# A change to a kernel

A Trainium2 kernel in Tile for eight cores. Each change is traced through the code before it is run; then its result is given, and at the end why.

## The inputs

From the reference program:

~~~python
kernel_name = 'mk_xattn_ffn_d1_seqx_r4_750c02'
~~~

The reference program's inputs, by name, type and shape, before any split over the cores:

~~~text
x: bfloat16 [16, 128, 512]
ctx_2048: bfloat16 [16, 128, 512]
L0_xattn_w_in: bfloat16 [384, 128]
L0_xattn_b_in: bfloat16 [384]
L0_xattn_w_out: bfloat16 [128, 128]
L0_xattn_b_out: bfloat16 [128]
L0_xattn_w_ct: bfloat16 [128, 128]
L0_xattn_b_ct: bfloat16 [128]
L0_ffn_Wr: bfloat16 [16, 512]
L0_ffn_bias: bfloat16 [16]
L0_ffn_Wg: bfloat16 [16, 512, 256]
L0_ffn_Wu: bfloat16 [16, 512, 256]
L0_ffn_Wd: bfloat16 [16, 256, 512]
L0_ffn_sWg: bfloat16 [512, 256]
L0_ffn_sWu: bfloat16 [512, 256]
L0_ffn_sWd: bfloat16 [256, 512]
~~~

## The kernel

This version passes the check below. Lines that stand in the diff are not repeated here, as marked.

~~~python
import numpy as np
import ml_dtypes
import concourse.bass as bass
from concourse import mybir
import concourse.replica_groups as rg
BF = mybir.dt.bfloat16
FP16 = mybir.dt.float16
I32 = mybir.dt.int32
F32 = mybir.dt.float32
U32 = mybir.dt.uint32
AF = mybir.ActivationFunctionType
ALU = mybir.AluOpType
AX = mybir.AxisListType
# ... lines 14 to 19 stand in the diff
    c = np.zeros((128, 512), np.float32)
    c[:, 0:128] = np.eye(128)
    p = np.arange(128) % 64
    k = np.arange(64)
    c[:, 128:192] = k[None, :] >= p[:, None]
    c[:, 192:256] = k[None, :] <= p[:, None]
    c[:, 256:272] = np.arange(16)[None, :]
    c[:, 272:400] = np.triu(np.ones((128, 128)), 1)
    return c.astype(ml_dtypes.bfloat16)
def kernel(tc, ins, outs):
    nc = tc.nc
    out = outs[0]
    x_d, ctx_d = ins["x"], ins["ctx_2048"]
    PS = bass.MemoryType.PSUM
    with (
        tc.tile_pool(name="sb", bufs=1) as sb,
        tc.tile_pool(name="wk", bufs=2) as wk,
        tc.tile_pool(name="ps", bufs=1, space=PS) as ps,
    ):
        def big():
            return ps.tile([128, 2, 512], F32, name="big", tag="big", bufs=2)
        def acc():
            return ps.tile([128, 2, 512], F32, name="acc", tag="acc", bufs=1)
        def gen(shape=(128, 512), dt=F32):
            return ps.tile(list(shape), dt, name="gen", tag="gen", bufs=2)
        nc.scalar.preload_act_table_set("natural_log_exp_and_others")
        x = sb.tile([128, 2, 512], BF, name="x")
        nc.sync.dma_start(out=x[:, 0], in_=x_d[0])
# ... lines 48 to 55 stand in the diff
        for n, o, l in (("L0_xattn_b_out", 384, 128), ("L0_xattn_b_ct", 512, 128), ("L0_ffn_bias", 640, 16)):
            nc.sync.dma_start(out=rows[:, o:o + l], in_=ins[n].rearrange("(o n) -> o n", o=1))
        wout = sb.tile([128, 128], BF, name="wout")
        nc.sync.dma_start(out=wout[:], in_=ins["L0_xattn_w_out"][:, :])
        wct = sb.tile([128, 128], BF, name="wct")
        nc.sync.dma_start(out=wct[:], in_=ins["L0_xattn_w_ct"][:, :])
        wr = sb.tile([16, 512], BF, name="wr")
        nc.sync.dma_start(out=wr[:], in_=ins["L0_ffn_Wr"][:, :])
        ctx = sb.tile([128, 2, 512], BF, name="ctx")
        nc.sync.dma_start(out=ctx[:], in_=ctx_d.rearrange("b e t -> e b t"))
        wg = sb.tile([128, NE + 1, 4, 256], BF, name="wg")
        wu = sb.tile([128, NE + 1, 4, 256], BF, name="wu")
        wd = sb.tile([128, NE + 1, 2, 512], BF, name="wd")
        for s in range(NE + 1):
            g_d = ins["L0_ffn_sWg"][:, :] if s == 0 else ins["L0_ffn_Wg"][s - 1]
            u_d = ins["L0_ffn_sWu"][:, :] if s == 0 else ins["L0_ffn_Wu"][s - 1]
            d_d = ins["L0_ffn_sWd"][:, :] if s == 0 else ins["L0_ffn_Wd"][s - 1]
            nc.sync.dma_start(out=wg[:, s], in_=g_d.rearrange("(c p) i -> p c i", p=128))
            nc.sync.dma_start(out=wu[:, s], in_=u_d.rearrange("(c p) i -> p c i", p=128))
            nc.sync.dma_start(out=wd[:, s], in_=d_d.rearrange("(c p) h -> p c h", p=128))
        ident = cst[:, 0:128]
        tri = cst[:, 128:256].rearrange("p (a c) -> p a c", a=2)
        iota16 = cst[:, 256:272]
        pre_m = cst[:, 272:400]
        iota = sb.tile([128, 512], FP16, name="iota")
        nc.sync.dma_start(out=iota[:], in_=nc.inline_tensor(np.tile(np.arange(512, dtype=np.float16), (128, 1)), name="iota_blob")[:, :])
        ones = sb.tile([128, 128], BF, name="ones")
# ... lines 83 to 98 stand in the diff
            nc.gpsimd.memset(t[:, 0:64], 0.0)
            nc.gpsimd.memset(t[:, 576:640], 0.0)
        vt = [sb.tile([128, 8, 4, 34], BF, name=f"v{b}") for b in range(2)]
        for b in range(2):
            nc.gpsimd.memset(vt[b][:], 0.0)
            for a in range(2):
                nc.gpsimd.memset(vt[b][64 * a:64 * a + 64, :, :, 17 * a + 16:17 * a + 17], 1.0)
        wop = sb.tile([128, 4, 2, 16], BF, name="wop")
        nc.gpsimd.tensor_copy(wop[:], wout[:].rearrange("o (a i d) -> o i a d", a=2, i=4))
        bvp = sb.tile([1, 128], BF, name="bvp")
# ... lines 109 to 115 stand in the diff
        hot = sb.tile([128, 512], BF, name="hot")
        nc.vector.memset(hot[:], 0.0)
        hones = sb.tile([1, 512], BF, name="hones")
        nc.vector.memset(hones[:], 1.0)
        wt = acc()
        def warm(n):
# ... lines 122 to 142 stand in the diff
            if k == 0:
                tp = pb[0] = gen((128, 128), BF)
                nc.tensor.transpose(tp[:], wop[:].rearrange("o i a d -> o (i a d)"), ident)
            elif k == 1:
                nc.vector.tensor_copy(woT[:], pb[0][:])
            elif k == 2:
                cp = pb[1] = gen((128, 8))
                nc.tensor.matmul(cp[:, 4:5], lhsT=bvp[:], rhs=one, start=True, stop=True)
                nc.tensor.matmul(cp[:, 5:6], lhsT=rows[:, 512:640], rhs=one, start=True, stop=True)
            elif k == 3:
                nc.vector.tensor_copy(cols[:, 4:6], pb[1][:, 4:6])
                nc.vector.tensor_copy(bvb[:], cols[:, 4:5])
            elif k == 4:
                cp2 = pb[2] = gen((1, 128))
                nc.tensor.matmul(cp2[:], lhsT=bvb[:], rhs=woT[:], start=True, stop=False)
                nc.tensor.matmul(cp2[:], lhsT=one, rhs=rows[:, 384:512], start=False, stop=True)
            elif k == 5:
                nc.vector.tensor_copy(brow[:], pb[2][:])
            elif k == 6:
                tpr = pb[3] = gen((128, 4, 16), BF)
                for c in range(4):
                    nc.tensor.transpose(tpr[:, c], wr[:, c * 128:(c + 1) * 128], ident[0:16, 0:16])
            else:
                nc.vector.tensor_copy(wrT[:], pb[3][:])
        def ln_stats(src):
            st = wk.tile([128, 6], F32, name="st", tag="st")
            nc.vector.bn_stats(st[:], src)
            return st
        def ln_rs(st):
            mv = wk.tile([128, 2], F32, name="mv", tag="mv")
            nc.vector.bn_aggr(mv[:], st[:])
            ln = wk.tile([128, 1], F32, name="ln", tag="ln")
            nc.scalar.activation(ln[:], mv[:, 1:2], AF.Ln, bias=eps[:])
            rs = wk.tile([128, 1], F32, name="rs", tag="rs")
            nc.scalar.activation(rs[:], ln[:], AF.Exp, scale=-0.5)
            return mv, rs
        def ln_apply(src, dst, mr):
            nc.vector.tensor_scalar(dst, src, mr[0][:, 0:1], mr[1][:], op0=ALU.subtract, op1=ALU.mult)
        x1 = sb.tile([128, 2, 512], F32, name="x1")
        xn2 = sb.tile([128, 2, 512], BF, name="xn2")
# ... lines 183 to 209 stand in the diff
                for j in range(4):
                    nc.tensor.matmul(pv[:, j * 128:j * 128 + 128], lhsT=xp[b][:, 64 + j * 128:192 + j * 128], rhs=wv[:], start=True, stop=True)
            else:
                for j in range(5):
                    c0, c1 = (64 if j == 0 else 0), (64 if j == 4 else 128)
                    nc.tensor.matmul(pv[:, j * 128 - 64 + c0:j * 128 - 64 + c1], lhsT=xp[b][:, j * 128:128 + j * 128], rhs=wv[:, c0:c1], start=True, stop=True)
            return pv
        def v_cp(b, g, pv):
            pvv = pv[:].rearrange("p (j a h d) -> p j a h d", j=4, a=2, h=4)
            for a in range(2):
                k = a if g == 0 else 1 - a
                nc.vector.tensor_copy(vt[b][64 * a:64 * a + 64, k::2, :, 17 * a:17 * a + 16], pvv[64 * a:64 * a + 64, :, k])
        scs, es, os_ = {}, {}, {}
        def S(u):
            b, p, j = u // 8, u % 2, (u // 2) % 4
# ... lines 225 to 238 stand in the diff
            ev = e[:].rearrange("p l (s c) -> p l s c", s=3)[:, :, 0::2, :]
            nc.vector.tensor_tensor(ev, ev, tri.unsqueeze(1).to_broadcast([128, 4, 2, 64]), op=ALU.mult)
        def oview(b):
            return os_[b][:, :, 0:272].rearrange("p i (j z c) -> p i j z c", j=4, z=2)
        def AV(u):
            b, p, j = u // 8, u % 2, (u // 2) % 4
            if u % 8 == 0:
                os_[b] = acc()
            ov = oview(b)
            first = j == 0
            for cs in (((0, j, 64, 0, 128), (1, j, 0, 0, 128)), ((0, j - 1, 0, 64, 64), (1, j + 1, 128, 0, 64))):
                for z in range(2):
                    for l, q, c0, m0, m in cs:
                        if not 0 <= q < 4:
# ... lines 253 to 259 stand in the diff
                        first = False
        def heat(b, p):
            nc.tensor.matmul(os_[b][:, p, 272:512], lhsT=hot[:, 0:128], rhs=hot[:, 0:240], start=False, stop=False, skip_group_check=True)
        def tail(b):
            t = {}
            t["on"] = wk.tile([128, 4, 2, 4, 16], BF, name="on", tag="on")
            t["rec"] = wk.tile([128, 2, 16, 1], F32, name="rec", tag="rec")
            t["oT"] = wk.tile([128, 512], BF, name="oT", tag="oT")
            t["y"] = wk.tile([128, 512], BF, name="y", tag="y")
            t["st"] = wk.tile([128, 2, 6], F32, name="st2", tag="st2")
            def norm(g):
                ov = os_[b][:, :, 0:272].rearrange("p i (g c) -> p i g c", c=17)[:, :, 8 * g:8 * g + 8, :]
                rec = t["rec"][:, :, 8 * g:8 * g + 8]
                nc.vector.reciprocal(rec, ov[:, :, :, 16:17])
                for k in range(2):
                    nc.vector.tensor_tensor(t["on"][:, 2 * g + k], ov[:, :, 4 * k:4 * k + 4, 0:16], rec[:, :, 4 * k:4 * k + 4].to_broadcast([128, 2, 4, 16]), op=ALU.mult)
            def trans_mm(h0, h1):
                tp = gen((128, 512), BF)
                for k in range(2 * h0, 2 * h1):
                    nc.tensor.transpose(tp[:, k * 128:(k + 1) * 128], t["on"][:, k].rearrange("p i g d -> p (i g d)"), ident)
                t["tp", h0] = tp
            def trans_cp(h0, h1):
                nc.scalar.copy(t["oT"][:, 256 * h0:256 * h1], t["tp", h0][:, 256 * h0:256 * h1])
            def wo_mm(h0, h1):
                c = slice(256 * h0, 256 * h1)
                t["po", h0] = gen()
                nc.tensor.matmul(t["po", h0][:, c], lhsT=woT[:], rhs=t["oT"][:, c], start=True, stop=False)
                nc.tensor.matmul(t["po", h0][:, c], lhsT=brow[:], rhs=hones[0:1, 0:256 * (h1 - h0)], start=False, stop=True)
            def wo_cp(h0, h1):
                c = slice(256 * h0, 256 * h1)
                nc.vector.scalar_tensor_tensor(t["y"][:, c], t["po", h0][:, c], 0.0, ctx[:, b, c], op0=ALU.max, op1=ALU.mult)
            def wc_mm(h0, h1):
                c = slice(256 * h0, 256 * h1)
                t["pc", h0] = gen()
                nc.tensor.matmul(t["pc", h0][:, c], lhsT=wct[:], rhs=t["y"][:, c], start=True, stop=True)
            def wc_cp(h0, h1):
                c = slice(256 * h0, 256 * h1)
                nc.vector.scalar_tensor_tensor(x1[:, b, c], t["pc", h0][:, c], cols[:, 5:6], x[:, b, c], op0=ALU.add, op1=ALU.add)
                for g in range(h0, h1):
                    nc.vector.bn_stats(t["st"][:, g], x1[:, b, 256 * g:256 * g + 256])
            def ln2a():
                t["mr"] = ln_rs(t["st"])
            def ln2b():
                for g in range(2):
                    ln_apply(x1[:, b, g * 256:g * 256 + 256], xn2[:, b, g * 256:g * 256 + 256], t["mr"])
            def xt_mm():
                tp = t["xt"] = gen((128, 4, 128), BF)
                for c in range(4):
                    nc.tensor.transpose(tp[:, c], xn2[:, b, c * 128:(c + 1) * 128], ident)
            def xt_cp():
                nc.scalar.copy(xT[:, 0:2, b * 128:(b + 1) * 128], t["xt"][:, 0:2])
                nc.vector.tensor_copy(xT[:, 2:4, b * 128:(b + 1) * 128], t["xt"][:, 2:4])
            def lg_mm():
                pl = t["pl"] = gen((128, 16))
                for c in range(4):
                    nc.tensor.matmul(pl[:], lhsT=xT[:, c, b * 128:(b + 1) * 128], rhs=wrT[:, c], start=(c == 0), stop=False)
# ... lines 316 to 350 stand in the diff
                if b == 1:
                    nc.tensor.matmul(sp[:], lhsT=ones[:], rhs=Mh[:, 0], start=False, stop=False)
                nc.tensor.matmul(sp[:], lhsT=ones[:], rhs=Gh[:, 0], start=False, stop=False)
# ... lines 354 to 402 stand in the diff
            for g in range(2):
                at(pre, 9, T0["norm"], g)
            at(pe, 9, T0["trans_mm"], 0, 2)
            at(post, 10, T0["trans_cp"], 0, 2)
            at(pe, 10, T0["wo_mm"], 0, 2)
            at(post, 11, T0["wo_cp"], 0, 2)
            at(pe, 11, T0["wc_mm"], 0, 2)
            at(post, 12, T0["wc_cp"], 0, 2)
            at(post, 13, T0["ln2a"])
            at(post, 14, T0["ln2b"])
            at(pe, 14, T0["xt_mm"])
            at(post, 15, T0["xt_cp"])
            at(pe, 15, T0["lg_mm"])
            at(post, 15, T1["norm"], 0)
            at(pe, 15, T1["trans_mm"], 0, 1)
            def go(d, u):
# ... lines 419 to 496 stand in the diff
                for k in range(2):
                    e = 2 * q + k
                    r = nc.tensor.value_load(orow[0:1, 0, e:e + 1], min_val=0, max_val=512)
                    for gm, (w, m) in enumerate(((wg, 0), (wg, 1), (wu, 0), (wu, 1))):
                        for c in range(4):
                            nc.tensor.matmul(gu[:, k, gm * CAP:(gm + 1) * CAP], lhsT=w[:, e + 1, c, m * 128:(m + 1) * 128], rhs=xg[:, c, bass.ds(r, CAP)], start=(c == 0), stop=(c == 3))
                a_ = wk.tile([128, 2, 2 * CAP], BF, name="a_", tag="a_")
                nc.scalar.activation(a_[:], gu[:, :, 0:2 * CAP], AF.Silu)
                h_ = hs[q] = wk.tile([128, 2, 2, CAP], BF, name="h_", tag="h_")
                nc.vector.tensor_tensor(h_[:].rearrange("p k m t -> p k (m t)"), a_[:], gu[:, :, 2 * CAP:4 * CAP], op=ALU.mult)
            def dn(q):
                for k in range(2):
                    e = 2 * q + k
                    yp = gen((128, 4, CAP))
                    for c in range(4):
                        for m in range(2):
                            nc.tensor.matmul(yp[:, c], lhsT=wd[:, e + 1, m, c * 128:(c + 1) * 128], rhs=hs[q][:, k, m], start=(m == 0), stop=(m == 1))
                    r = nc.vector.value_load(orow[0:1, 0, e:e + 1], min_val=0, max_val=512)
                    nc.vector.tensor_copy(yT[:, :, bass.ds(r, CAP)], yp[:])
# ... lines 516 to 530 stand in the diff
                tp = gen((128, 512), BF)
                for k in range(4):
                    nc.tensor.transpose(tp[:, k * 128:(k + 1) * 128], yT[:, k, c * 128:(c + 1) * 128], ident)
                y_ = wk.tile([128, 512], BF, name="y_", tag="y_", bufs=4)
                if c % 2:
                    nc.vector.tensor_copy(y_[:], tp[:])
                else:
                    nc.scalar.copy(y_[:], tp[:])
                hs["y", c] = y_
            for b in range(2):
                for c in range(4):
                    nc.tensor.matmul(fo[:, b], lhsT=SwT[:, c, b * 128:(b + 1) * 128], rhs=hs["y", c][:], start=False, stop=(c == 3))
        res = sb.tile([128, 2, 512], BF, name="res")
        for b in range(2):
            nc.vector.tensor_tensor(res[:, b], fo[:, b], x1[:, b], op=ALU.add)
        every = sb.tile([128, 8, 2, 512], BF, name="every")
        pid = nc.sync.partition_id()
        with tc.collective(replica_groups=[list(range(8))], shared_outs=[every[:]], sems=2) as cc:
            for arm in tc.SwitchCoreId(n=128, engines=[ET.Pool]):
                rank = arm.logical % 8
                dst = rg.PhysicalAddress.from_phys(rg.logical_to_physical_core_id(arm.logical - rank))
                mask = rg.get_dma_mask_from_physical(arm.pa.phys, dst.phys)
                for b in range(2):
                    cc.remote_dma(every[:, rank, b], res[:, b], remote_sem=cc.sems[b], pid=dst.pnc, routing_id=dst.rid, dma_engine_mask=mask)
                if rank == 0:
                    n = sum(bin(rg.get_dma_mask_from_physical(rg.logical_to_physical_core_id(arm.logical + r), dst.phys)).count("1") for r in range(8))
                    for b in range(2):
                        cc.wait_inc(cc.sems[b], n, acquire=[every[:, :, b]])
        with tc.If(pid == 0):
            ov = out.rearrange("(r b) e t -> b e r t", b=2)
            for b in range(2):
                nc.sync.dma_start(out=ov[b], in_=every[:, :, b])
~~~

## The check

Each version is built for the chip and then run in the instruction-level simulator with its race detector on. The run must end, and the outputs must be finite and agree with the reference within bounds. A version can fail by a data race, a semaphore race, a deadlock, NaN or inf, wrong values, a read of memory that it has not written, or a refusal by the build. The simulator fills memory that was never written with NaN and refuses most reads of bytes that still belong to an earlier tile. Tile gives a tile its slot at its first write; tiles of one tag take their slots in the order in which the code first writes them, while other ready work may be reordered; a deadlock over slots is found when the kernel is built.

## Change 1, to the kernel above

~~~diff
--- before.py
+++ after.py
@@ -14,6 +14,7 @@
 SH = ("core_a", "core_b", "hbm")
 NE = 16
 CAP = 96
+HEADS = ((0, 0), (0, 1), (1, 0), (1, 1), (0, 2), (0, 3), (1, 2), (1, 3))
 def input_shard_spec():
     return {"x": (SH, None, None), "ctx_2048": (SH, None, None)}
 def _consts():
@@ -48,8 +49,12 @@
         cst = sb.tile([128, 512], BF, name="cst")
         cd = nc.inline_tensor(_consts(), name="cst_blob")
         nc.sync.dma_start(out=cst[:], in_=cd[:, :])
-        win = sb.tile([128, 3, 128], BF, name="win")
-        nc.sync.dma_start(out=win[:], in_=ins["L0_xattn_w_in"].rearrange("(j p) e -> p j e", p=128))
+        wqp = sb.tile([128, 2, 2, 128], BF, name="wqp")
+        w_in = ins["L0_xattn_w_in"]
+        for i in range(4):
+            nc.sync.dma_start(out=wqp[32 * i:32 * i + 16], in_=w_in[0:256, :].rearrange("(j a i d) e -> i d j a e", j=2, a=2, i=4)[i])
+        win = sb.tile([128, 128], BF, name="win")
+        nc.sync.dma_start(out=win[:], in_=w_in[256:384, :])
         rows = sb.tile([1, 512 + 128 + 128 + 16], BF, name="rows")
         nc.sync.dma_start(out=rows[:, 0:384], in_=ins["L0_xattn_b_in"].rearrange("(o n) -> o n", o=1))
         nc.sync.dma_start(out=x[:, 1], in_=x_d[1])
@@ -83,16 +88,16 @@
         nc.vector.memset(ones[:], 1.0)
         eps = sb.tile([128, 1], F32, name="eps")
         nc.vector.memset(eps[:], 1e-5)
-        wqk = sb.tile([128, 2, 8, 32], BF, name="wqk")
-        nc.vector.memset(wqk[:], 0.0)
-        rpad = sb.tile([1, 2, 8, 32], BF, name="rpad")
+        rpad = sb.tile([1, 8, 32], BF, name="rpad")
         nc.gpsimd.memset(rpad[:], 0.0)
-        nc.gpsimd.tensor_copy(rpad[:, :, :, 0:16], rows[:, 0:256].rearrange("p (j h d) -> p j h d", j=2, h=8))
-        qt = [[sb.tile([128, 640], BF, name=f"q{b}{a}") for a in range(2)] for b in range(2)]
+        nc.gpsimd.tensor_copy(rpad[:, :, 0:16], rows[:, 0:128].rearrange("p (h d) -> p h d", h=8))
+        wM = sb.tile([128, 8, 128], BF, name="wM")
+        bqc = sb.tile([128, 2], BF, name="bqc")
+        qqt = [sb.tile([128, 5120], BF, name=f"qq{b}", tag=f"qq{b}") for b in range(2)]
+        qq = [t[:].rearrange("p (h c) -> p h c", h=8) for t in qqt]
         for b in range(2):
-            for a in range(2):
-                nc.gpsimd.memset(qt[b][a][:, 0:64], 0.0)
-                nc.gpsimd.memset(qt[b][a][:, 576:640], 0.0)
+            for o in (0, 576):
+                nc.gpsimd.memset(qq[b][:, :, o:o + 64], 0.0)
         xp = [sb.tile([128, 640], BF, name=f"xn{b}") for b in range(2)]
         xn = [t[:, 64:576] for t in xp]
         for t in xp:
@@ -109,7 +114,7 @@
         nc.gpsimd.tensor_copy(bvp[:].rearrange("o (i a d) -> o i a d", a=2, i=4), rows[:, 256:384].rearrange("o (a i d) -> o i a d", a=2, i=4))
         wv = sb.tile([128, 128], BF, name="wv")
         woT = sb.tile([128, 128], BF, name="woT")
-        cols = sb.tile([128, 8], F32, name="cols")
+        cols = sb.tile([128, 16], F32, name="cols")
         bvb = sb.tile([128, 1], BF, name="bvb")
         wrT = sb.tile([128, 4, 16], BF, name="wrT")
         one = ones[0:1, 0:1]
@@ -122,21 +127,27 @@
             for _ in range(n):
                 nc.tensor.matmul(wt[:, 0], lhsT=hot[:, 0:128], rhs=hot[:], start=True, stop=True)
         def prep_a():
-            for j in range(3):
-                tp = gen((128, 128), BF)
-                nc.tensor.transpose(tp[:], win[:, j], ident)
-                if j == 0:
-                    nc.vector.tensor_copy(wqk[:, j, :, 0:16], tp[:].rearrange("p (h d) -> p h d", h=8))
-                elif j == 1:
-                    nc.scalar.copy(wqk[:, j, :, 0:16], tp[:].rearrange("p (h d) -> p h d", h=8))
-                else:
-                    nc.scalar.copy(wv[:], tp[:])
+            mp = big()
+            for n, (a, i) in enumerate(HEADS):
+                r = slice(32 * i, 32 * i + 16)
+                nc.tensor.matmul(mp[:, n // 4, (n % 4) * 128:(n % 4) * 128 + 128], lhsT=wqp[r, 0, a, :], rhs=wqp[r, 1, a, :], start=True, stop=True, tile_position=(32 * i, 0))
+            nc.vector.tensor_copy(wM[:, 0:4].rearrange("p h e -> p (h e)"), mp[:, 0])
+            nc.scalar.copy(wM[:, 4:8].rearrange("p h e -> p (h e)"), mp[:, 1])
+        def prep_v():
+            tp = gen((128, 128), BF)
+            nc.tensor.transpose(tp[:], win[:], ident)
+            nc.scalar.copy(wv[:], tp[:])
         def prep_b():
-            cp = gen((128, 8))
-            for j in range(2):
-                for a in range(2):
-                    nc.tensor.matmul(cp[:, 2 * j + a:2 * j + a + 1], lhsT=rpad[:, j, 4 * a:4 * a + 4, :], rhs=one, start=True, stop=True)
-            nc.vector.tensor_copy(cols[:, 0:4], cp[:, 0:4])
+            cp = gen((128, 2))
+            for a in range(2):
+                nc.tensor.matmul(cp[:, a:a + 1], lhsT=rpad[:, 4 * a:4 * a + 4, :], rhs=one, start=True, stop=True)
+            nc.vector.tensor_copy(bqc[:], cp[:])
+            cb = gen((128, 8))
+            for n in range(8):
+                a, i = HEADS[n]
+                r = slice(32 * i, 32 * i + 16)
+                nc.tensor.matmul(cb[:, n:n + 1], lhsT=wqp[r, 1, a, :], rhs=bqc[r, a:a + 1], start=True, stop=True, tile_position=(32 * i, 0))
+            nc.vector.tensor_copy(cols[:, 8:16], cb[:])
         brow = sb.tile([1, 128], BF, name="brow")
         pb = {}
         def prep_c(k):
@@ -183,27 +194,21 @@
         xT = sb.tile([128, 4, 256], BF, name="xT")
         Mh = sb.tile([128, 2, 16], BF, name="Mh")
         Gh = sb.tile([128, 2, 16], BF, name="Gh")
-        Ak = sb.tile([128, 2, 2, 512], BF, name="Ak")
+        Ak = sb.tile([128, 2, 512], BF, name="Ak")
         Ss = sb.tile([128, 2, 512], BF, name="Ss")
         dg = sb.tile([128, 2, 2, 128], BF, name="dg")
         SwT = sb.tile([128, 4, 256], BF, name="SwT")
-        xg = sb.tile([128, 4, 512 + CAP], BF, name="xg")
-        nc.gpsimd.memset(xg[:, :, 512:512 + CAP], 0.0)
-        yT = sb.tile([128, 4, 512 + CAP], BF, name="yT")
-        nc.gpsimd.memset(yT[:], 0.0)
         orow = sb.tile([1, 2, 16], I32, name="orow")
-        kt = [[sb.tile([128, 512], BF, name=f"k{b}{a}") for a in range(2)] for b in range(2)]
-        def qk_mm(b, j, a, p_=None):
+        def qq_mm(b, n, p_=None):
             p_ = gen()[:] if p_ is None else p_
-            nc.tensor.matmul(p_, lhsT=wqk[:, j, 4 * a:4 * a + 4, :], rhs=xn[b], start=True, stop=True)
+            nc.tensor.matmul(p_, lhsT=wM[:, n], rhs=xn[b], start=True, stop=True)
             return p_
-        def qk_cp(b, j, a, p_, act):
-            dst = kt[b][a][:] if j else qt[b][a][:, 64:576]
-            bias = cols[:, 2 * j + a:2 * j + a + 1]
-            if act:
+        def qq_cp(b, n, p_, eng):
+            dst, bias = qq[b][:, n, 64:576], cols[:, 8 + n:9 + n]
+            if eng == "A":
                 nc.scalar.activation(dst, p_, AF.Identity, bias=bias)
             else:
-                nc.vector.tensor_scalar(dst, p_, bias, None, op0=ALU.add)
+                (nc.vector if eng == "V" else nc.gpsimd).tensor_scalar(dst, p_, bias, None, op0=ALU.add)
         def v_mm(b, g):
             pv = gen()
             if g == 0:
@@ -225,14 +230,13 @@
             sc = scs[u] = big()
             for l in range(2):
                 kb = 2 * j + l
-                for z in range(2):
-                    i = 2 * p + z
-                    for a in range(2):
-                        nc.tensor.matmul(
-                            sc[64 * a:64 * a + 64, z, l * 192:l * 192 + 192],
-                            lhsT=kt[b][a][32 * i:32 * i + 16, kb * 64:kb * 64 + 64],
-                            rhs=qt[b][a][32 * i:32 * i + 16, kb * 64:kb * 64 + 192],
-                            start=True, stop=True, tile_position=(32 * i, 64 * a))
+                for a in range(2):
+                    n = 4 * p + 2 * a
+                    nc.tensor.matmul(
+                        sc[64 * a:64 * a + 64, l, 0:384],
+                        lhsT=xp[b][:, 64 + kb * 64:128 + kb * 64],
+                        rhs=qq[b][:, n:n + 2, kb * 64:kb * 64 + 192],
+                        start=True, stop=True, tile_position=(0, 64 * a))
         def X(u):
             e = es[u] = wk.tile([128, 4, 192], BF, name="e", tag="e", bufs=4)
             nc.scalar.activation(e[:].rearrange("p (z l) c -> p z (l c)", z=2), scs[u][:, :, 0:384], AF.Exp, scale=0.25)
@@ -253,7 +257,7 @@
                             continue
                         nc.tensor.matmul(
                             ov[m0:m0 + m, p, q, z, :],
-                            lhsT=es[u][:, 2 * z + l, c0:c0 + m],
+                            lhsT=es[u][:, 2 * l + z, c0:c0 + m],
                             rhs=vt[b][:, 2 * j + l, 2 * p + z, :],
                             start=first, stop=False,
                             tile_position=(0, m0), skip_group_check=True)
@@ -316,35 +320,43 @@
                 nc.tensor.matmul(pl[:], lhsT=ones[0:1, :], rhs=rows[:, 640:656], start=False, stop=True)
             def route():
                 lg = wk.tile([128, 16], F32, name="lg", tag="lg")
-                nc.vector.tensor_copy(lg[:], t["pl"][:])
-                m8 = t["m8"] = wk.tile([128, 8], F32, name="m8", tag="m8")
-                nc.vector.max(m8[:], lg[:])
+                m8 = wk.tile([128, 8], F32, name="m8", tag="m8")
+                nm = wk.tile([128, 1], F32, name="nm", tag="nm")
                 ix = wk.tile([128, 8], U32, name="ix", tag="ix")
-                nc.vector.max_index(ix[:], m8[:], lg[:])
                 ixf = t["ixf"] = wk.tile([128, 2], F32, name="ixf", tag="ixf")
-                nc.vector.tensor_copy(ixf[:], ix[:, 0:2])
-                t["lg"] = lg
                 oh = wk.tile([128, 16], BF, name="oh", tag="oh")
-                nc.vector.tensor_scalar(oh[:], iota16, ixf[:, 0:1], None, op0=ALU.is_equal)
-                nc.vector.scalar_tensor_tensor(Mh[:, b], iota16, ixf[:, 1:2], oh[:], op0=ALU.is_equal, op1=ALU.add)
                 gt = wk.tile([128, 16], BF, name="gt", tag="gt")
-                nc.vector.tensor_scalar(gt[:], iota16, ixf[:, 0:1], None, op0=ALU.is_gt)
-                nc.vector.scalar_tensor_tensor(Gh[:, b], iota16, ixf[:, 1:2], gt[:], op0=ALU.is_gt, op1=ALU.add)
-            def weights():
-                lg, m8 = t["lg"], t["m8"]
-                nm = wk.tile([128, 1], F32, name="nm", tag="nm")
-                nc.vector.tensor_scalar(nm[:], m8[:, 0:1], -1.0, None, op0=ALU.mult)
                 ex = wk.tile([128, 16], F32, name="ex", tag="ex")
                 z = wk.tile([128, 1], F32, name="z", tag="z")
-                nc.scalar.activation(ex[:], lg[:], AF.Exp, bias=nm[:], accum_out=z[:])
                 e2 = wk.tile([128, 1], F32, name="e2", tag="e2")
-                nc.scalar.activation(e2[:], m8[:, 1:2], AF.Exp, bias=nm[:])
+                def r3():
+                    nc.vector.tensor_scalar(nm[:], m8[:, 0:1], -1.0, None, op0=ALU.mult)
+                    nc.scalar.activation(ex[:], lg[:], AF.Exp, bias=nm[:], accum_out=z[:])
+                    nc.scalar.activation(e2[:], m8[:, 1:2], AF.Exp, bias=nm[:])
+                t["z"], t["e2"] = z, e2
+                return [
+                    lambda: nc.vector.tensor_copy(lg[:], t["pl"][:]),
+                    lambda: nc.vector.max(m8[:], lg[:]),
+                    lambda: nc.vector.max_index(ix[:], m8[:], lg[:]),
+                    r3,
+                    lambda: nc.vector.tensor_copy(ixf[:], ix[:, 0:2]),
+                    lambda: nc.vector.tensor_scalar(oh[:], iota16, ixf[:, 0:1], None, op0=ALU.is_equal),
+                    lambda: nc.vector.tensor_scalar(gt[:], iota16, ixf[:, 0:1], None, op0=ALU.is_gt),
+                    lambda: nc.vector.scalar_tensor_tensor(Mh[:, b], iota16, ixf[:, 1:2], oh[:], op0=ALU.is_equal, op1=ALU.add),
+                    lambda: nc.vector.scalar_tensor_tensor(Gh[:, b], iota16, ixf[:, 1:2], gt[:], op0=ALU.is_gt, op1=ALU.add),
+                ]
+            def weights():
                 s = wk.tile([128, 1], F32, name="s", tag="s")
-                nc.vector.scalar_tensor_tensor(s[:], z[:], 1e-9, e2[:], op0=ALU.mult, op1=ALU.add)
-                nc.vector.tensor_scalar(s[:], s[:], 1.0, None, op0=ALU.add)
-                w12 = t["w12"] = wk.tile([128, 2], F32, name="w12", tag="w12")
-                nc.vector.reciprocal(w12[:, 0:1], s[:])
-                nc.vector.tensor_tensor(w12[:, 1:2], w12[:, 0:1], e2[:], op=ALU.mult)
+                w12 = wk.tile([128, 3], F32, name="w12", tag="w12")
+                return [
+                    lambda: nc.vector.scalar_tensor_tensor(s[:], t["z"][:], 1e-9, t["e2"][:], op0=ALU.mult, op1=ALU.add),
+                    lambda: nc.vector.tensor_scalar(s[:], s[:], 1.0, None, op0=ALU.add),
+                    lambda: nc.vector.reciprocal(w12[:, 2:3], s[:]),
+                    lambda: nc.vector.tensor_tensor(w12[:, 1:2], w12[:, 2:3], t["e2"][:], op=ALU.mult),
+                    lambda: nc.vector.tensor_tensor(w12[:, 0:1], w12[:, 2:3], w12[:, 1:2], op=ALU.subtract),
+                    lambda: nc.vector.tensor_scalar(dg[:, b, 0], ident, w12[:, 0:1], None, op0=ALU.mult),
+                    lambda: nc.vector.tensor_scalar(dg[:, b, 1], ident, w12[:, 1:2], None, op0=ALU.mult),
+                ]
             def slots_mm():
                 sp = t["sp"] = gen((128, 16))
                 nc.tensor.matmul(sp[:], lhsT=pre_m, rhs=Mh[:, b], start=True, stop=False)
@@ -354,49 +366,46 @@
                 nc.tensor.matmul(sp[:], lhsT=ones[:], rhs=Gh[:, 1], start=False, stop=True)
             def slots():
                 sl = wk.tile([128, 2], F32, name="sl", tag="sl")
+                jk = wk.tile([128, 2, 16], F32, name="jk", tag="jk")
                 for k in range(2):
-                    jk = wk.tile([128, 16], F32, name="jk", tag="jk")
-                    nc.vector.scalar_tensor_tensor(jk[:], iota16, t["ixf"][:, k:k + 1], t["sp"][:], op0=ALU.is_equal, op1=ALU.mult, accum_out=sl[:, k:k + 1])
-                    nc.vector.tensor_scalar(Ak[:, b, k], iota[:], sl[:, k:k + 1], None, op0=ALU.is_equal)
-                nc.vector.tensor_tensor(Ss[:, b], Ak[:, b, 0], Ak[:, b, 1], op=ALU.add)
-            def diag():
-                for k in range(2):
-                    nc.vector.tensor_scalar(dg[:, b, k], ident, t["w12"][:, k:k + 1], None, op0=ALU.mult)
+                    nc.vector.scalar_tensor_tensor(jk[:, k], iota16, t["ixf"][:, k:k + 1], t["sp"][:], op0=ALU.is_equal, op1=ALU.mult, accum_out=sl[:, k:k + 1])
+                nc.vector.tensor_scalar(Ak[:, b], iota[:], sl[:, 0:1], None, op0=ALU.is_equal)
+                nc.vector.scalar_tensor_tensor(Ss[:, b], iota[:], sl[:, 1:2], Ak[:, b], op0=ALU.is_equal, op1=ALU.add)
             return locals()
         ET = mybir.EngineType
         with tc.manual_schedule(engines={ET.PE, ET.Activation, ET.DVE}):
-            warm(5)
+            warm(4)
             st0 = ln_stats(x[:, 0])
             mr0 = ln_rs(st0)
             prep_a()
+            prep_v()
             st1 = ln_stats(x[:, 1])
             prep_b()
-            warm(2)
+            warm(1)
             ln_apply(x[:, 0], xn[0], mr0)
-            q0, k0 = big(), big()
-            for a in range(2):
-                qk_mm(0, 0, a, q0[:, a])
-                qk_mm(0, 1, a, k0[:, a])
+            qa, qb = big(), big()
+            ps0 = [qa[:, 0], qa[:, 1], qb[:, 0], qb[:, 1], gen()[:], gen()[:], wt[:, 0], wt[:, 1]]
+            for n in range(8):
+                qq_mm(0, n, ps0[n])
             mr1 = ln_rs(st1)
-            pv0 = v_mm(0, 0)
-            pv1 = v_mm(0, 1)
-            for a in range(2):
-                qk_cp(0, 0, a, q0[:, a], False)
-                qk_cp(0, 1, a, k0[:, a], True)
-            warm(5)
+            for n in range(8):
+                qq_cp(0, n, ps0[n], "VAVAVAVA"[n])
             pe, pre, post = {}, {}, {}
             def at(d, u, f, *a):
                 d.setdefault(u, []).append(lambda: f(*a))
             T0, T1 = tail(0), tail(1)
             box = {}
-            at(pre, 0, v_cp, 0, 0, pv0)
-            at(post, 0, lambda: (v_cp(0, 1, pv1), ln_apply(x[:, 1], xn[1], mr1)))
-            for n, (j, a) in enumerate(((0, 0), (1, 0), (0, 1), (1, 1))):
-                at(pe, 1 + n, lambda j=j, a=a: box.__setitem__((j, a), qk_mm(1, j, a)))
-                at(post, 2 + n, lambda j=j, a=a: qk_cp(1, j, a, box[j, a], j == 1))
+            def vstep(b, u):
+                for g in range(2):
+                    at(pe, u, lambda g=g: box.__setitem__((b, g), v_mm(b, g)))
+                    at(post, u, lambda g=g: v_cp(b, g, box[b, g]))
+            at(post, 0, ln_apply, x[:, 1], xn[1], mr1)
+            for n in range(8):
+                at(pe, 1 + n // 2, lambda n=n: box.__setitem__(n, qq_mm(1, n)))
+                at(post, 2 + n // 2, lambda n=n: qq_cp(1, n, box[n], "VAVAVAVA"[n]))
             for g in range(2):
-                at(pe, 5 + g, lambda g=g: box.__setitem__(g, v_mm(1, g)))
-                at(post, 6 + g, lambda g=g: v_cp(1, g, box[g]))
+                at(pe, 5 + g, lambda g=g: box.__setitem__((1, g), v_mm(1, g)))
+                at(post, 6 + g, lambda g=g: v_cp(1, g, box[1, g]))
             for k, u in ((0, 7), (2, 8), (4, 9), (6, 11)):
                 at(pe, u, prep_c, k)
                 at(post, u + 1, prep_c, k + 1)
@@ -419,78 +428,93 @@
                 for f in d.get(u, []):
                     f()
             S(0)
+            pv0 = v_mm(0, 0)
             S(1)
-            warm(1)
+            pv1 = v_mm(0, 1)
+            at(post, 0, lambda: (v_cp(0, 0, pv0), v_cp(0, 1, pv1)))
             for u in range(16):
                 go(pre, u)
                 X(u)
                 go(post, u)
                 if u + 2 < 16:
                     S(u + 2)
-                if u == 0:
-                    warm(2)
-                else:
+                if u:
                     AV(u - 1)
-                    heat((u - 1) // 8, (u - 1) % 2)
                 go(pe, u)
-                if u and u not in pe:
+                if u > 9:
                     heat((u - 1) // 8, (u - 1) % 2)
             AV(15)
+            xy = sb.tile([128, 5120], BF, name="xy", tag="qq0")
+            nc.gpsimd.memset(xy[:], 0.0)
+            xg = xy[:, 0:4 * (512 + CAP)].rearrange("p (c t) -> p c t", c=4)
+            yT = xy[:, 4 * (512 + CAP):8 * (512 + CAP)].rearrange("p (c t) -> p c t", c=4)
+            r0, r1 = T0["route"](), None
             T1["norm"](1)
             T1["trans_cp"](0, 1)
             T1["wo_mm"](0, 1)
             T1["trans_mm"](1, 2)
+            def do(l, n):
+                for _ in range(n):
+                    if l:
+                        l.pop(0)()
             T1["wo_cp"](0, 1)
+            do(r0, 1)
             T1["trans_cp"](1, 2)
             T1["wc_mm"](0, 1)
             T1["wo_mm"](1, 2)
-            T1["wc_cp"](0, 1)
+            do(r0, 1)
             T1["wo_cp"](1, 2)
             T1["wc_mm"](1, 2)
+            T1["wc_cp"](0, 1)
             T1["wc_cp"](1, 2)
             T1["ln2a"]()
+            do(r0, 4)
             T1["ln2b"]()
+            do(r0, 1)
             T1["xt_mm"]()
             T1["xt_cp"]()
             T1["lg_mm"]()
-            T0["route"]()
-            T1["route"]()
+            do(r0, 9)
+            w0 = T0["weights"]()
+            r1 = T1["route"]()
+            do(w0, 1)
+            while r1 or w0:
+                do(r1, 1)
+                do(w0, 1 if len(w0) > 2 or not r1 else 0)
+            nc.scalar.preload_act_table_set("silu_and_others")
+            gu = acc()
+            for k, w in ((0, wg), (1, wu)):
+                for m in range(2):
+                    for c in range(4):
+                        nc.tensor.matmul(gu[:, k, m * 256:(m + 1) * 256], lhsT=w[:, 0, c, m * 128:(m + 1) * 128], rhs=xT[:, c], start=(c == 0), stop=(c == 3))
+            T0["slots_mm"]()
+            T1["slots_mm"]()
+            T0["slots"]()
+            T1["slots"]()
+            xgp = [big(), big()]
+            for b in range(2):
+                for c in range(4):
+                    nc.tensor.matmul(xgp[c // 2][:, c % 2], lhsT=xn2[:, b, c * 128:(c + 1) * 128], rhs=Ss[:, b], start=(b == 0), stop=(b == 1))
             ow = gen((1, 2, 16))
             for b in range(2):
                 nc.tensor.matmul(ow[:, 0], lhsT=ones[:, 0:1], rhs=Gh[:, b], start=(b == 0), stop=(b == 1))
             for b in range(2):
                 nc.tensor.matmul(ow[:, 1], lhsT=ones[:, 0:1], rhs=Mh[:, b], start=(b == 0), stop=(b == 1))
-            T0["slots_mm"]()
-            T0["slots"]()
-            T1["slots_mm"]()
-            T1["slots"]()
             nc.vector.tensor_copy(orow[:], ow[:])
-            for b, T in enumerate((T0, T1)):
-                T["weights"]()
-                T["diag"]()
+            sa = wk.tile([128, 2, 256], BF, name="sa", tag="sa")
+            for c in range(4):
+                if c % 2:
+                    nc.scalar.copy(xg[:, c, 0:512], xgp[c // 2][:, c % 2])
+                else:
+                    nc.vector.tensor_copy(xg[:, c, 0:512], xgp[c // 2][:, c % 2])
+            nc.scalar.activation(sa[:].rearrange("p m t -> p (m t)"), gu[:, 0], AF.Silu)
+            sh = wk.tile([128, 2, 256], BF, name="sh", tag="sh")
+            nc.vector.tensor_tensor(sh[:], sa[:], gu[:, 1].rearrange("p (m t) -> p m t", m=2), op=ALU.mult)
             fo = acc()
-            w_s = lambda w, k: w[:, 0, k // 2, (k % 2) * 128:(k % 2) * 128 + 128]
+            w1 = T1["weights"]()
             def down(h_, s, b):
                 for m in range(2):
                     nc.tensor.matmul(fo[:, b], lhsT=h_[:, m, b * 128:(b + 1) * 128], rhs=wd[:, s, m], start=(m == 0), stop=False)
-            gu = big()
-            for k, w in ((0, wg), (1, wu)):
-                for m in range(2):
-                    for c in range(4):
-                        nc.tensor.matmul(gu[:, k, m * 256:(m + 1) * 256], lhsT=w[:, 0, c, m * 128:(m + 1) * 128], rhs=xT[:, c], start=(c == 0), stop=(c == 3))
-            xgp = []
-            for c in range(4):
-                p_ = gen()
-                for b in range(2):
-                    nc.tensor.matmul(p_[:], lhsT=xn2[:, b, c * 128:(c + 1) * 128], rhs=Ss[:, b], start=(b == 0), stop=(b == 1))
-                if c % 2:
-                    nc.scalar.copy(xg[:, c, 0:512], p_[:])
-                else:
-                    nc.vector.tensor_copy(xg[:, c, 0:512], p_[:])
-            sa = wk.tile([128, 2, 256], BF, name="sa", tag="sa")
-            nc.scalar.activation(sa[:].rearrange("p m t -> p (m t)"), gu[:, 0], AF.Silu)
-            sh = wk.tile([128, 2, 256], BF, name="sh", tag="sh")
-            nc.vector.tensor_tensor(sh[:], sa[:], gu[:, 1].rearrange("p (m t) -> p m t", m=2), op=ALU.mult)
             hs = {}
             def up(q):
                 gu = big()
@@ -516,15 +540,17 @@
             for q in range(NE // 2):
                 up(q)
                 if q == 0:
+                    do(w1, 9)
+                if q == 1:
                     for b in range(2):
                         down(sh, 0, b)
                     for c in range(4):
                         p_ = gen((128, 256))
                         for b in range(2):
-                            for k in range(2):
-                                nc.tensor.matmul(p_[:, b * 128:b * 128 + 128], lhsT=Ak[:, b, k, c * 128:(c + 1) * 128], rhs=dg[:, b, k], start=(k == 0), stop=(k == 1))
+                            for k, S_ in ((0, Ak), (1, Ss)):
+                                nc.tensor.matmul(p_[:, b * 128:b * 128 + 128], lhsT=S_[:, b, c * 128:(c + 1) * 128], rhs=dg[:, b, k], start=(k == 0), stop=(k == 1))
                         nc.scalar.copy(SwT[:, c], p_[:])
-                else:
+                if q:
                     dn(q - 1)
             dn(NE // 2 - 1)
             for c in range(4):
~~~

### Trace

1. Hunks in order.
- `HEADS` added: eight (a, i) pairs.
- `wqp` [128,2,2,128] loaded by four DMAs into partitions 32i..32i+15; `win` shrinks to [128,128].
- `wqk`, `qt`, `kt` removed; `wM`, `bqc` and the `qq` tiles (tags qq0, qq1) added; `rpad` shrinks.
- `cols` widened to 16.
- `prep_a` becomes eight row-tiled matmuls into `mp` (tag big); `prep_v` is split off; `prep_b` gains `cb` (tag gen), with eight more row-tiled matmuls.
- `Ak` halves; `xg` and `yT` move into `xy` (tag qq0).
- `qq_mm`, `qq_cp` replace the q/k pair; `S` contracts over 128 channels; `AV` indexes `2 * l + z`.
- `route` and `weights` become lists of lambdas; `diag` is folded in; `slots` is reworked.
- Schedule: `ps0` uses two bigs, two gens and the `wt` banks; the tail is interleaved; `gu` is acc, `xgp` is big.
- `SwT` and `down` move to q == 1.

2. `wqp` load. 2·2·4·16 = 256 rows, and `[i]` leaves [16,2,2,128], equal to the destination slice. Readers use only `r = slice(32 * i, 32 * i + 16)`, so the unwritten partitions 16..31 of each quadrant are never read.

3. Algebra. `mp` gives sum over d of Wq[d,e]·Wk[d,f]. As lhsT, `wM[:, n]` yields Wk^T Wq xn. `cb` gives Wk^T bq, added through `cols[:, 8 + n:9 + n]`. The missing key bias would add bk·q, the same for all keys of one query, and the ones column of `vt` normalises it away. Head order: n = 4p + 2a + z must be (a, 2p + z). n = 0 is (0,0), n = 3 is (1,1), n = 5 is (0,3), n = 7 is (1,3). The values agree.

4. `S` / `X` / `AV`. Scores for l go to bank l with z in the inner 192-column halves, so N = 384 within 512. kb = 7 reads columns 448..639, the last of 640. `X` copies bank-major, so e's index is 2l + z, as `lhsT=es[u][:, 2 * l + z, c0:c0 + m]` reads. The two matmuls for a = 0 and 1 share row tile 0 and differ in column tile (partitions 0-63 and 64-127), which may share a bank.

5. `prep_a` row tiles. Do different row tiles write one PSUM bank with nothing between them? `tile_position=(32 * i, 0)` and the output `mp[:, n // 4, ...]`: n = 0 is row tile 0, bank 0, columns 0..127; n = 1 is row tile 32, bank 0, columns 128..255; n = 2 is row tile 0 again; n = 3 is row tile 32. Bank 1 receives row tiles 64, 96, 64, 96. Every output covers 128 partitions, hence all four quadrants. The Trainium skill's PSUM page states that different row tiles cannot access one PSUM bank at the same time, that software must synchronise them, and that such writes raise a collision from four fp32 columns up; here each writes 128.

6. Does anything separate those matmuls? Operands are ready once the four `wqp` DMAs land, and the loop emits no copy between n = 0 and n = 1. Both are PE instructions in one tile, so Tile adds queue order only. The skill's TensorE page says that matmuls in distinct row groups run concurrently, starting about 4 ns apart, while 128 columns need over 50 ns. Completion in program order does not stop the streams from overlapping. The replaced `S` wrote `sc[..., z, ...]` with i = 2p + z, so each bank had one row tile. `mp` has two per bank. No line closes this.

7. `cb` repeats it: one gen bank takes all four row tiles at columns n = 0..7: 0, 32, 0, 32, 64, 96, 64, 96. These are single-column writes, for which the PSUM page reports silently wrong sums on the chip. The matmuls wait for the `bqc` copy once, and then run without separation. This place comes after `mp`.

8. Start-up slots. big: `mp`, `qa`, `qb`; `qa` takes a free slot and `qb` waits for the two `wM` copies, which come earlier on DVE and ACT. gen: `tp`, `cp`, `cb`, `ps0[4]`, `ps0[5]`; each predecessor's copy stands earlier. `wt` is released after `qq_cp` n = 6 and 7, before AV(0) needs acc. These orders are acyclic.

9. Loop. `qq_mm(1, n)` runs at pe 1..4, two gens per trip, copied at post 2..5. S(8) is issued at u = 6, after the last copies. For n = 0 and 1, the slots come from `pv0` and `pv1`, copied at post 0. `heat` starts at u = 10 with (1, 1), after AV(9) has opened that bank.

10. Tail slots. Could T0's `pl`, held from pe 15, block T1's `po`? `tp0` is freed by ACT `trans_cp(0,1)`, so `po0` can take that slot. `wo_cp(0,1)` and then `do(r0, 1)` free both slots. The old order held `pl` longer, past T1's `lg_mm`, so the allocator does take whichever slot is free. `pc0` and `po1` then use the slots of `po0`, `pl` and `tp1` as these fall free. No cycle appears.

11. `xy`. 8·608 = 4864 of 5120 columns; the last qq0 reader is S(7), far before. The memset precedes the `xg` and `yT` writes in code, so padding columns are zero. The loop over `r1` and `w0` ends: while r1 runs, w0 holds at two, then drains. `do(w1, 9)` at q = 0 writes `dg[:, 1]` before q = 1 reads it. Ak·(w1 − w2) + Ss·w2 = A0·w1 + A1·w2, since Ss = A0 + A1. Both `r3` calls precede `preload_act_table_set("silu_and_others")`.

12. Space. Added: `qq` 20480, `wM` 2048, `wqp` 1024 bytes per partition. Removed: `qt` 5120, `kt` 4096, `xg` and `yT` 9728, `wqk` 1024, half of `Ak` 2048, two thirds of `win` 512. Growth is near 1 KiB.

13. Weighing. Arithmetic, slots and reuse hold. The open fault is `mp`: row tiles 0 and 32 write bank 0 back to back with no wait, and `cb` does likewise later. It recurs on every run, and `mp` is met first, early in the kernel. The forecast is a PSUM bank conflict; the doubt is whether the simulator's detector models conflicts between row tiles.

Verdict before the run: it fails with a data race (chance of passing: 37 in 100).

### Result

The version failed with a data race.

~~~text
concourse.bass_interp.WorkerRaceCondition: Worker process crashed during simulation: 1 (exit code 1), 2 (exit code 1), 3 (exit code 1), 4 (exit code 1), 5 (exit code 1), 6 (exit code 1), 7 (exit code 1)
Worker 1 raised bass_rust.PsumBankConflict: PSUM bank conflict (core 0): PE WRITE(big_253) and the earlier PE WRITE(big_253) both use PSUM bank 2, partitions 0-31, and nothing orders them: the earlier instruction is PE instruction #10 and engine PE is only synchronized with PE instructions through #0. PSUM collision: two Tensor Engine matmuls from different row tiles (stationary operands at SBUF partitions 0 and 32, tiling mode 32x128) write the same PSUM bank quadrant (partitions 0-127 and 0-127) without ordering. The PE array runs different row tiles of one tiling mode concurrently; on trn2  [cut]
Prior Instruction I-254 :  PE Matmult out=[dt.float32@big_253_set:[[1024, 128], [1, 128]]] in=[dt.bfloat16@wqp_108_set+256:[[512, 16], [1, 128]], dt.bfloat16@wqp_108_set:[[512, 16], [1, 128]]] start_tensor_calc=True stop_tensor_calc=True tile_size=(32, 128) tile_position=(0, 0) ldweights=False  layer=timed_kernel
Current Instruction I-255 :  PE Matmult out=[dt.float32@big_253_set+128:[[1024, 128], [1, 128]]] in=[dt.bfloat16@wqp_108_set+16640:[[512, 16], [1, 128]], dt.bfloat16@wqp_108_set+16384:[[512, 16], [1, 128]]] start_tensor_calc=True stop_tensor_calc=True tile_size=(32, 128) tile_position=(32, 0) ldweights=False  layer=timed_kernel
Prior Instruction Traceback:
File "kernel.py", line 380, in kernel
prep_a()
File "kernel.py", line 133, in prep_a
nc.tensor.matmul(mp[:, n // 4, (n % 4) * 128:(n % 4) * 128 + 128], lhsT=wqp[r, 0, a, :], rhs=wqp[r, 1, a, :], start=True, stop=True, tile_position=(32 * i, 0))
~~~

## Trying a fix

Steps 5 and 6 found it: the message's `big_253`, bank 2, has I-254 from row tile 0 and I-255 from row tile 32, unordered. Step 7 found the same slip in `cb`. A repair must give each of the four row tiles its own bank, in both places.

~~~diff
--- before.py
+++ after.py
@@ -128,10 +128,10 @@
                 nc.tensor.matmul(wt[:, 0], lhsT=hot[:, 0:128], rhs=hot[:], start=True, stop=True)
         def prep_a():
-            mp = big()
+            mp = [big(), big()]
             for n, (a, i) in enumerate(HEADS):
                 r = slice(32 * i, 32 * i + 16)
-                nc.tensor.matmul(mp[:, n // 4, (n % 4) * 128:(n % 4) * 128 + 128], lhsT=wqp[r, 0, a, :], rhs=wqp[r, 1, a, :], start=True, stop=True, tile_position=(32 * i, 0))
-            nc.vector.tensor_copy(wM[:, 0:4].rearrange("p h e -> p (h e)"), mp[:, 0])
-            nc.scalar.copy(wM[:, 4:8].rearrange("p h e -> p (h e)"), mp[:, 1])
+                nc.tensor.matmul(mp[n // 4][:, i % 2, a * 128:a * 128 + 128], lhsT=wqp[r, 0, a, :], rhs=wqp[r, 1, a, :], start=True, stop=True, tile_position=(32 * i, 0))
+            nc.vector.tensor_copy(wM[:, 0:4].rearrange("p (a z) e -> p a z e", a=2), mp[0][:, :, 0:256].rearrange("p z (a e) -> p a z e", a=2))
+            nc.scalar.copy(wM[:, 4:8].rearrange("p (a z) e -> p a z e", a=2), mp[1][:, :, 0:256].rearrange("p z (a e) -> p a z e", a=2))
         def prep_v():
             tp = gen((128, 128), BF)
@@ -143,10 +143,11 @@
                 nc.tensor.matmul(cp[:, a:a + 1], lhsT=rpad[:, 4 * a:4 * a + 4, :], rhs=one, start=True, stop=True)
             nc.vector.tensor_copy(bqc[:], cp[:])
-            cb = gen((128, 8))
+            cb = [big(), big()]
             for n in range(8):
                 a, i = HEADS[n]
                 r = slice(32 * i, 32 * i + 16)
-                nc.tensor.matmul(cb[:, n:n + 1], lhsT=wqp[r, 1, a, :], rhs=bqc[r, a:a + 1], start=True, stop=True, tile_position=(32 * i, 0))
-            nc.vector.tensor_copy(cols[:, 8:16], cb[:])
+                nc.tensor.matmul(cb[n // 4][:, i % 2, a:a + 1], lhsT=wqp[r, 1, a, :], rhs=bqc[r, a:a + 1], start=True, stop=True, tile_position=(32 * i, 0))
+            for p in range(2):
+                nc.vector.tensor_copy(cols[:, 8 + 4 * p:12 + 4 * p].rearrange("p (a z) -> p a z", a=2), cb[p][:, :, 0:2].rearrange("p z a -> p a z"))
         brow = sb.tile([1, 128], BF, name="brow")
         pb = {}
~~~

Row tile i now owns bank i % 2 of tile i // 2, so no bank sees two row tiles, and the copies restore the order 4p + 2a + z. The big slots pass from `mp` to `cb` to `qa` and `qb`, each copied out earlier in code, so no slot cycle arises. The space is unchanged. What remains is an untested tail: its slots, and the rounding of the folded bf16 weights. These weigh less than the cured fault. Chance of passing: 77 in 100.

The patched version passed the check.

The run confirms that the patched version builds, ends, agrees with the reference and meets no conflict in `mp` or `cb`; it was not run on a chip. The patch cures the fault, and the order of heads is kept. The try's sentence that a repair must give each row tile its own bank is too strict: a real wait between the writes of two row tiles to one bank would also order them. The patch changes some waits: `cb` leaves `gen` and waits for `big` slots that the `wM` copies free, and `qa` and `qb` then wait for the copies of `cb`. The `cb` hunk was not tested alone, so no run proves it needed.

## Why change 1 failed

The deciding rule is in the skill's PSUM page: two row tiles of one tiling mode may not write one bank × quadrant unordered, disjoint columns included; and by the Tile page Tile leaves two TensorE writes into one tile to queue order. Before the change, the preparation had no such pair: `prep_a` transposed through all 128 partitions, and `prep_b` contracted over one partition, in row tile 0.

The fault is real on a chip too: the page measured error 1004 from four columns up. The failing version was not run there.

The trace in hindsight. The forecast was right. Step 5 decided it, with step 6 closing off any ordering.

One slip, without effect: step 12, "Growth is near 1 KiB". Its listed items do give 1024 bytes, but `rpad` also drops 512, while `jk` adds 128, `cols` 32, `w12` 8 and `bqc` 4, so unpadded growth is 684 bytes.

Step 10's free-slot reading of the allocator is an inference.

Step 13's doubt is settled: the detector does model row tiles. The second place, `cb` in step 7, was not reached by the failing run, and the patched version gives its row tiles separate banks too. The arithmetic, `xy` and the slot order of the loop and tail stay in the patched version, which passed the check. At the start the order in `big` differs from step 8's: two slots for `mp`, two for `cb`, then `qa` and `qb`.

To carry over. When a change adds matmuls with `tile_position=(32 * i, 0)`, list the row tile, the tiling mode, the PSUM bank and the output partitions of each one: two row tiles of one tiling mode may write one bank × quadrant only with a wait or an explicit drain between them, and disjoint columns or queue order do not count.
